# A change to a kernel

A Trainium2 kernel in raw Bass. Each change is traced through the code before it is run; then its result is given, and at the end why.

## The inputs

The reference program's inputs, by name, type and shape:

~~~text
x: float32 [16, 256, 128]
ctx_1024: float32 [16, 64, 128]
L0_attn_gamma: float32 [128]
L0_attn_w_q: float32 [128, 1024]
L0_attn_w_kv: float32 [128, 2048]
L0_attn_null_kv: float32 [16, 4, 64]
L0_attn_q_scale: float32 [64]
L0_attn_k_scale: float32 [64]
L0_attn_w_out: float32 [1024, 128]
L0_xattn_wq: float32 [16, 8, 8]
L0_xattn_bq: float32 [16, 8]
L0_xattn_wk: float32 [16, 8, 8]
L0_xattn_bk: float32 [16, 8]
L0_xattn_wv: float32 [16, 8, 8]
L0_xattn_bv: float32 [16, 8]
L0_xattn_wo: float32 [128, 128]
L0_xattn_bo: float32 [128]
L0_ffn_W1: float32 [8, 512, 128]
L0_ffn_b1: float32 [8, 512]
L0_ffn_W2: float32 [8, 128, 512]
L0_ffn_b2: float32 [8, 128]
~~~

## The kernel

This version passes the check below. Parts that the changes do not touch are left out, as marked.

~~~python
import math
from contextlib import ExitStack
import numpy as np
import concourse.bass as bass
from concourse import mybir
F32 = mybir.dt.float32
F32R = mybir.dt.float32r
ALU = mybir.AluOpType
ACT = mybir.ActivationFunctionType
AX = mybir.AxisListType
P = 128
NB, SEQ = 16, 256
NT = SEQ // P
H, DH = 16, 64
HP = H // 2
HD = H * DH
NULLS = 2
NN = H * NULLS
# ... lines 19 to 27 left out
QK_CHUNKS = 8
V_CHUNKS = 8
V_DVE, V_ACT = (0, 2), (1, 3, 4, 5, 6, 7)
# ... lines 31 to 36 left out
class Steps:
    def __init__(self, sem):
        self.sem, self.n, self.offset = sem, 0, 0
    def mark(self, ins):
        ins.then_inc(self.sem, 1)
        self.n += 1
    def value(self):
        return self.n + self.offset
    def wait(self, eng):
        eng.wait_ge(self.sem, self.value())
    def enter_loop(self, i, per_turn):
        self.offset, self.before, self.per_turn = i * per_turn, self.n, per_turn
# ... lines 49 to 57 left out
def program(nc, x, ctxT, gamma, w_q, w_kv, wqT, wvT, wout, nk, nvT, q_scale, k_scale,
            xwq, xwk, xwv, xbq, xbk, xbv, xwoT, xbo, w1b, w2T, b2, ident_in, dist_in, nullbias_in,
            hmask_in, out):
    with ExitStack() as ctx:
        def sb(name, shape, dt=F32):
            return ctx.enter_context(nc.sbuf_tensor(name, shape, dt))
        def sem(name):
            return ctx.enter_context(nc.semaphore(name))
        psS = [ctx.enter_context(nc.psum_tensor(f"psS{k}", [P, 512], F32)) for k in range(2)]
        psT = [ctx.enter_context(nc.psum_tensor(f"psT{k}", [P, 512], F32)) for k in range(2)]
        psJ = [ctx.enter_context(nc.psum_tensor(f"psJ{k}", [P, 512], F32)) for k in range(2)]
# ... lines 69 to 72 left out
        nullbias = sb("nullbias", [P, NT, NN])
# ... lines 74 to 77 left out
        wqk_hi = sb("wqk_hi", [P, 2 * HD], F32R)
        wqk_lo = sb("wqk_lo", [P, 2 * HD], F32R)
        wn_hi = sb("wn_hi", [P, NN], F32R)
        wn_lo = sb("wn_lo", [P, NN], F32R)
        m_hi = sb("m_hi", [P, H * P], F32R)
        m_lo = sb("m_lo", [P, H * P], F32R)
        null_v = sb("null_v", [NN, P])
        nkrow = sb("nkrow", [NN, 2 * DH])
        nksc = sb("nksc", [NN, 2 * DH])
# ... lines 87 to 104 left out
        qk = [sb(f"qk{t}", [P, 2 * HD]) for t in range(NT)]
# ... lines 106 to 119 left out
        pr = [sb(f"pr{t}", [P, H, P * (t + 1)]) for t in range(NT)]
        nmin = sb("nmin", [P, NT, H])
        nulld = sb("nulld", [P, NT, NN])
        dparts = sb("dparts", [P, NT, H, 1 + NULLS])
        den = sb("den", [P, NT, H])
        rden = sb("rden", [P, NT, H])
        pnn = sb("pnn", [P, NT, NN])
        pnT = sb("pnT", [NN, NT, P])
# ... lines 128 to 147 left out
        LN = ("ln1", "ln2", "ln3", "ln4")
        st = {n: sb(f"{n}_st", [P, NT, 6]) for n in LN}
        mv = {n: sb(f"{n}_mv", [P, NT, 2]) for n in LN}
        ve = {n: sb(f"{n}_ve", [P, NT]) for n in LN}
        lv = {n: sb(f"{n}_lv", [P, NT]) for n in LN}
        sd = {n: sb(f"{n}_sd", [P, NT]) for n in LN}
# ... lines 154 to 165 stand in the diff
        xin_loaded = sem("xin_loaded")
        xres_loaded = sem("xres_loaded")
        ffn_loaded = sem("ffn_loaded")
# ... lines 169 to 171 left out
        m_ready = sem("m_ready")
# ... lines 173 to 195 left out
        dve_step = sem("dve_step")
        kscale_ready = sem("kscale_ready")
        nkssq_ready = sem("nkssq_ready")
        nkrow_ready = sem("nkrow_ready")
        wsplit_ready = sem("wsplit_ready")
        wn_split = sem("wn_split")
        m_split = sem("m_split")
# ... lines 203 to 227 left out
        nkT_copied = sem("nkT_copied")
        kvx_copied = sem("kvx_copied")
# ... lines 230 to 261 left out
        def schedule(eng, iteration, steps=None, per_turn=0):
            for i in range(FIRST):
                iteration(i, i % 2 == 1, (i - 1) // 2)
            with eng.Fori(0, TURNS) as turn:
                if steps:
                    steps.enter_loop(turn, per_turn)
                for half in range(2):
                    iteration(2 * turn + (FIRST + half), half == 1, turn + half)
# ... lines 270 to 273 left out
        def stages(i):
            if isinstance(i, int):
                return i + 2 < NB, i + 1 < NB, i >= 1, i >= 2
            return True, True, True, True
        block = ctx.enter_context(nc.Block())
        @block.sync
# ... lines 280 to 295 stand in the diff
            sp.dma_start(dist[:], dist_in).then_inc(a_loaded, 16)
            sp.dma_start(nullbias[:], nullbias_in).then_inc(a_loaded, 16)
            sp.dma_start(xres[:], x_dram[:, 0]).then_inc(xres_loaded, 16)
            sp.dma_start(ctxT_s, ctxT).then_inc(g_loaded, 16)
            sp.dma_start(hmask[:], hmask_in).then_inc(g_loaded, 16)
            for k, (w, b) in enumerate(((xwq, xbq), (xwk, xbk), (xwv, xbv))):
                sp.dma_start(xw[:, k, :], w).then_inc(g_loaded, 16)
                sp.dma_start(xb[:, k:k + 1], b).then_inc(g_loaded, 16)
            sp.dma_start(xwo[:], xwoT).then_inc(g_loaded, 16)
            sp.dma_start(bo[:], xbo.broadcast_to([P, P])).then_inc(g_loaded, 16)
# ... lines 306 to 310 left out
            def iteration(i, w, g):
# ... lines 312 to 318 left out
                if w and not (isinstance(g, int) and g + 1 >= GROUPS):
# ... lines 320 to 334 left out
        def _(pe):
# ... lines 336 to 338 left out
                    need(pe, *read[bank])
                read[bank] = (read_by, value)
            def split_product(dst, hi, lo, whi, wlo):
# ... lines 342 to 353 stand in the diff
                    r = slice(DH * (h % 2), DH * (h % 2) + DH)
                    mm = pe.matmul(psJ[h % 2][:, NULLS * (h // 2):NULLS * (h // 2 + 1)], wqT_s[r, h // 2, :],
                                   nkT[r, NULLS * h:NULLS * (h + 1)], start=True, stop=True)
                mm.then_inc(wn_ready, 1)
            def merged_values():
                for c in range(H // 4):
                    take(f'J{c % 2}', m_split, c + 1)
                    for j, h in enumerate(score_heads(0, c)):
                        r = slice(DH * (h % 2), DH * (h % 2) + DH)
                        mm = pe.matmul(psJ[c % 2][:, P * j:P * (j + 1)], wvT_s[r, h // 2, :],
                                       wout_s[r, h // 2, :], start=True, stop=True)
                    mm.then_inc(m_ready, 1)
                take('J0', nullv_copied, 1)
                for p in range(HP):
                    mm = pe.matmul(psJ[0][0:NN, 0:P], nvT_s[:, p, :], wout_s[:, p, :],
                                   start=(p == 0), stop=(p == HP - 1))
                mm.then_inc(nullv_ready, 1)
            def context_kv():
                pe.wait_ge(g_loaded, 16 * 10)
                for k in range(4):
                    take(f'J{(k + 1) % 2}', kvx_copied, k + 1)
                    pe.matmul(psJ[(k + 1) % 2][:], xw[:, 1 + k // 2, :], ctxT_s[:, 512 * (k % 2):512 * (k % 2) + 512],
                              start=True, stop=True).then_inc(kvx_ready, 1)
            def xn_turn(n):
                pe.wait_ge(xn_ready, n + 1)
                take('J0', xnT_split, n + 1)
                for t in range(NT):
                    mm = pe.transpose(psJ[0][:, P * t:P * (t + 1)], xn[:, t, :], ident[:])
                mm.then_inc(xnT_ready, 1)
# ... lines 383 to 394 stand in the diff
                    mm = split_product(psJ[0][:, NN * t:NN * (t + 1)], xnT_hi[:, tok], xnT_lo[:, tok],
                                       wn_hi[:], wn_lo[:])
# ... lines 397 to 402 stand in the diff
                    take(f'J{c % 2}', v_copied_dve, len(V_DVE) * n + V_DVE.index(c) + 1)
                tok, col = slice(P * t, P * (t + 1)), slice(512 * j, 512 * (j + 1))
                split_product(psJ[c % 2][:], xnT_hi[:, tok], xnT_lo[:, tok],
                              m_hi[:, col], m_lo[:, col]).then_inc(v_ready, 1)
            def turn_qk(n, c):
                t, half, isk = c // 4, (c // 2) % 2, c % 2
                if half == 0:
                    pe.wait_ge(qk_normed, 2 * NT * n + 2 * t + isk + 1)
                take(f'S{isk}', kT_copied if isk else qT_copied, 2 * NT * n + c // 2 + 1)
                for j in range(4):
                    col = HD * isk + P * (4 * half + j)
                    mm = pe.transpose(psS[isk][:, P * j:P * (j + 1)], qk[t][:, col:col + P], ident[:])
                mm.then_inc(qkT_ready, 1)
            def scores(b, t, c):
# ... lines 417 to 419 left out
                before = 4 * c if t == 0 else H + 2 * c
                k = c % 2
                take(f'S{k}', scores_masked, NT * H * b + before + heads)
                for j, h in enumerate(score_heads(t, c)):
                    r = slice(DH * (h % 2), DH * (h % 2) + DH)
# ... lines 425 to 442 left out
            def weigh_values(b, c):
                t, first = (0, 0) if c < TILE_PC[0] else (1, TILE_PC[0])
                if c == 0:
                    pe.wait_ge(v_copied_dve, len(V_DVE) * (b + 1))
                    pe.wait_ge(v_copied_act, len(V_ACT) * (b + 1))
# ... lines 448 to 455 left out
            def turn_nulls(b, t):
                pe.wait_ge(pnn_ready, NT * b + t + 1)
                take('J1', pnT_copied, NT * b + t + 1)
                pe.transpose(psJ[1][0:NN, 0:P], pnn[:, t, :], ident[:]).then_inc(nullT_ready, 1)
# ... lines 460 to 462 left out
            def x1_turn(b):
                pe.wait_ge(x1_ready, NT * (b + 1))
                take('J1', x1T_copied, b + 1)
                for t in range(NT):
                    mm = pe.transpose(psJ[1][:, P * t:P * (t + 1)], x1[:, t, :], ident[:])
                mm.then_inc(x1T_ready, 1)
            def cross_q(b):
                pe.wait_ge(x1T_copied, b + 1)
                take('J1', xqT_copied, b + 1)
                pe.matmul(psJ[1][:, 0:SEQ], xw[:, 0, :], x1T[:], start=True, stop=True).then_inc(xqT_ready, 1)
            def cross_scores(b, k):
                t, half = k // 2, k % 2
# ... lines 475 to 496 left out
            def turn_ffn(g):
                pe.wait_ge(w12raw_copied, 2 * g + 2)
                take('J1', w12_copied, g + 1)
                for k in range(2):
                    mm = pe.transpose(psJ[1][:, P * k:P * (k + 1)], w12raw[:, k, :], ident[:])
                mm.then_inc(w12_ready, 1)
            def turn_cross_probs(b, k):
                t, half = k // 2, k % 2
# ... lines 505 to 507 left out
                for j in range(4):
                    p = 4 * half + j
                    mm = pe.transpose(psT[half][:, P * j:P * (j + 1)],
                                      xp[t][:, 2 * p:2 * p + 2, :].rearrange("p h k -> p (h k)"), ident[:])
                mm.then_inc(xprobsT_ready, 1)
            def weigh_cross_values(b, k):
                t, half = k // 2, k % 2
                pe.wait_ge(xpT_copied, XC * b + k + 1)
                for j in range(4):
                    mm = pe.matmul(psY[0][:, P * t:P * (t + 1)], xpT[half][:, P * j:P * (j + 1)],
                                   xv[:, 4 * half + j, :], start=(half == 0 and j == 0),
                                   stop=(half == 1 and j == 3))
                mm.then_inc(xpv_done, 1)
            def x2_turn(b):
                pe.wait_ge(x2_ready, b + 1)
                take('J1', x2T_copied, b + 1)
                for t in range(NT):
                    mm = pe.transpose(psJ[1][:, P * t:P * (t + 1)], x2[:, t, :], ident[:])
                mm.then_inc(x2T_ready, 1)
            def feed_forward(b, g):
                pe.wait_ge(x2T_copied, b + 1)
                pe.wait_ge(w12_copied, g + 1)
                pe.wait_ge(y2_added, b + 1)
                for t in range(NT):
# ... lines 532 to 558 stand in the diff
                if c:
                    cross_q(i - 1)
                scores(i, 0, 3)
                if a:
                    project_qk(i + 1, 0)
                for k in range(8):
                    scores(i, 1, k)
                    if a and k < 7:
                        project_qk(i + 1, k + 1)
                if a:
                    project_nulls(i + 1)
# ... lines 570 to 580 left out
                        cross_scores(i - 1, k + 2)
                weigh_values(i, 2)
                if c:
# ... lines 584 to 589 stand in the diff
                turn_probs(i, 5)
                if w:
                    merge_ffn(g)
# ... lines 593 to 605 left out
                for k in range(4):
                    if a:
                        project_v(i + 1, k)
# ... lines 609 to 612 left out
                for k in range(4):
                    if a:
                        turn_qk(i + 1, 2 * k)
                        turn_qk(i + 1, 2 * k + 1)
# ... lines 617 to 642 left out
        def _(dve):
            steps = Steps(dve_step)
            def wait_apart(semaphore, value):
                if not isinstance(value, int):
# ... lines 647 to 649 left out
            def ln_begin(name, src, tiles, count):
                for t in tiles:
                    steps.mark(dve.bn_stats(st[name][:, t, :], src[:, t, :]))
                wait_apart(dve_step, steps.value())
                for t in tiles:
                    steps.mark(dve.bn_aggr(mv[name][:, t, :], st[name][:, t, :]))
                steps.wait(dve)
                a, z = tiles[0], tiles[-1] + 1
                dve.tensor_scalar(ve[name][:, a:z], mv[name][:, a:z, 1], EPS, None, ALU.add).then_inc(var_ready[name], 1)
            def newton(y0, v, tmp, res, half):
                steps.mark(dve.tensor_tensor(tmp, y0, y0, ALU.mult))
                steps.wait(dve)
                steps.mark(dve.scalar_tensor_tensor(out=tmp, in0=tmp, scalar=-half, in1=v, op0=ALU.mult, op1=ALU.mult))
                steps.wait(dve)
                return dve.scalar_tensor_tensor(out=res, in0=tmp, scalar=1.5, in1=y0, op0=ALU.add, op1=ALU.mult)
            def ln_end(name, src, dst, tiles, count):
                dve.wait_ge(seed_ready[name], count)
                a, z = tiles[0], tiles[-1] + 1
                steps.mark(newton(sd[name][:, a:z], ve[name][:, a:z], nw[name][:, a:z], rs[name][:, a:z], 0.5))
                steps.wait(dve)
                for t in tiles:
                    last = dve.tensor_scalar(dst[:, t, :], src[:, t, :], mv[name][:, t, 0:1], rs[name][:, t:t + 1],
                                             ALU.subtract, ALU.mult)
                    if t != tiles[-1]:
# ... lines 674 to 688 stand in the diff
                                                    op0=ALU.mult, op1=ALU.mult))
                steps.wait(dve)
# ... lines 691 to 696 stand in the diff
                steps.mark(dve.scalar_tensor_tensor(out=nkrow[:, 0:DH], in0=nkrow[:, 0:DH], scalar=nkst[:, 5:6],
                                                    in1=nksc[:, 0:DH], op0=ALU.mult, op1=ALU.mult))
                steps.wait(dve)
                dve.tensor_copy(nkrow[:, DH:2 * DH], nkrow[:, 0:DH]).then_inc(nkrow_ready, 1)
            def split_wn():
                dve.wait_ge(wn_ready, 1)
                hi, lo = (w[:].rearrange("p (c r n) -> p c r n", r=2, n=NULLS) for w in (wn_hi, wn_lo))
                ps = [psJ[r][:, 0:NN // 2].rearrange("p (c n) -> p c n", n=NULLS) for r in range(2)]
                for r in range(2):
                    steps.mark(dve.tensor_copy(hi[:, :, r, :], ps[r]))
                steps.wait(dve)
                for r in range(2):
                    last = dve.tensor_tensor(lo[:, :, r, :], ps[r], hi[:, :, r, :].bitcast(F32), ALU.subtract)
# ... lines 710 to 724 stand in the diff
                dve.wait_ge(a_loaded, 32)
                for h, s in enumerate(slopes()):
                    dve.tensor_scalar(alibi[:, h, :], dist[:], float(s), None, ALU.mult).then_inc(alibi_ready, 1)
# ... lines 728 to 732 left out
            def split_xnT(n):
                dve.wait_ge(xnT_ready, n + 1)
                steps.mark(dve.tensor_scalar(xnT_hi[:], psJ[0][:, 0:SEQ], gam[:], None, ALU.mult))
                steps.wait(dve)
                dve.scalar_tensor_tensor(out=xnT_lo[:], in0=psJ[0][:, 0:SEQ], scalar=gam[:],
                                         in1=xnT_hi[:].bitcast(F32), op0=ALU.mult,
                                         op1=ALU.subtract).then_inc(xnT_split, 1)
            def sum_squares(n, t, half):
                dve.wait_ge(qk_squared, 2 * (NT * n + t) + half + 1)
                steps.mark(dve.tensor_reduce(ssq[:, t, H * half:H * (half + 1)],
                                             sq[:, HD * half:HD * (half + 1)].rearrange("p (h d) -> p h d", d=DH),
                                             AX.X, ALU.add))
            def floor_squares(t):
                steps.wait(dve)
                dve.tensor_scalar(ssq[:, t, :], ssq[:, t, :], 1e-24, None, ALU.max).then_inc(ssq_ready, 1)
            def norms(n, t):
                dve.wait_ge(qkseed_ready, NT * n + t + 1)
                newton(seedq[:, t, :], ssq[:, t, :], newt[:, t, :], rn[:, t, :], 0.5 * SEED_SCALE).then_inc(rn_ready, 1)
            def null_scores(n):
                dve.wait_ge(nullraw_copied, n + 1)
                dve.wait_ge(rn_ready, NT * (n + 1))
                steps.mark(dve.tensor_tensor(nullmul[:].rearrange("p t (h n) -> p t h n", n=NULLS),
                                             nullraw[:].rearrange("p t (h n) -> p t h n", n=NULLS),
                                             rn[:, :, 0:H].unsqueeze(3).broadcast_to([P, NT, H, NULLS]), ALU.mult))
                steps.wait(dve)
                steps.mark(dve.tensor_tensor(nullneg[:], nullmul[:], nullbias[:], ALU.add))
                steps.wait(dve)
                steps.mark(dve.tensor_reduce(nullmin[:], nullneg[:].rearrange("p t (h n) -> p t h n", n=NULLS),
                                             AX.X, ALU.min))
                steps.wait(dve)
            def copy_qk(n, c):
                t, j = c // 4, c % 4
                dve.wait_ge(qk_ready, QK_CHUNKS * n + c + 1)
                dve.tensor_copy(qk[t][:, 512 * j:512 * (j + 1)], psJ[c % 2][:]).then_inc(qk_copied_dve, 1)
            def copy_v(n, c):
                dve.wait_ge(v_ready, V_CHUNKS * n + c + 1)
                dve.tensor_copy(val[:, c // 4, 512 * (c % 4):512 * (c % 4) + 512], psJ[c % 2][:]).then_inc(v_copied_dve, 1)
            def copy_qT(n, k):
                t, half = k // 2, k % 2
                dve.wait_ge(qkT_ready, 4 * NT * n + 2 * k + 1)
                dve.tensor_copy(qT[:, 4 * half:4 * half + 4, P * t:P * (t + 1)],
                                psS[0][:].rearrange("p (c k) -> p c k", c=4)).then_inc(qT_copied, 1)
            def mask_scores(b, t, chunks):
                keys = P if t == 0 else SEQ
                for c in chunks:
                    wait_apart(scores_ready, PC * b + (0 if t == 0 else TILE_PC[0]) + c + 1)
                    for j, h in enumerate(score_heads(t, c)):
                        dve.tensor_tensor_reduce(pr[t][:, h, :], psS[c % 2][:, keys * j:keys * (j + 1)],
                                                 alibi[:, h, SEQ - keys:SEQ], 1.0, nullmin[:, t, h:h + 1],
                                                 ALU.add, ALU.min, nmin[:, t, h:h + 1]).then_inc(scores_masked, 1)
            def null_shift(b, t):
                dve.wait_ge(scores_masked, NT * H * b + H * (t + 1))
                dve.tensor_tensor(nulld[:, t, :].rearrange("p (h n) -> p h n", n=NULLS),
                                  nmin[:, t, :].unsqueeze(2).broadcast_to([P, H, NULLS]),
                                  nullneg[:, t, :].rearrange("p (h n) -> p h n", n=NULLS),
                                  ALU.subtract).then_inc(nulld_ready, 1)
            def denominators(b, t):
                dve.wait_ge(pn_ready, NT * b + t + 1)
                steps.mark(dve.tensor_reduce(den[:, t, :], dparts[:, t], AX.X, ALU.add))
                steps.wait(dve)
# ... lines 793 to 811 left out
            def cross_shift(b, k):
                t, half = k // 2, k % 2
                hs = slice(8 * half, 8 * half + 8)
                dve.wait_ge(xscores_ready, XC * b + k + 1)
                s = psS[half][:].rearrange("p (h k) -> p h k", h=8)
                steps.mark(dve.tensor_reduce(xmax[:, t, hs], s, AX.X, ALU.max))
                steps.wait(dve)
                dve.tensor_tensor(xp[t][:, hs, :], s, xmax[:, t, hs].unsqueeze(2).broadcast_to([P, 8, CTX]),
                                  ALU.subtract).then_inc(xs_sub, 1)
            def cross_denominators(b, t):
                dve.wait_ge(xexp_done, NT * b + t + 1)
                steps.mark(dve.tensor_reduce(xden[:, t, :], xp[t][:], AX.X, ALU.add))
                steps.wait(dve)
# ... lines 825 to 835 left out
            def add_h2(b):
                dve.wait_ge(h2_ready, b + 1)
                dve.wait_ge(x2b_ready, b + 1)
                dve.tensor_tensor(r3[:], psY[0][:, 0:SEQ].rearrange("p (t d) -> p t d", t=NT), x2b[:],
                                  ALU.add).then_inc(h2_added, 1)
                dve.wait_ge(h2_added, b + 1)
                ln_begin("ln4", r3, (0, 1), b + 1)
            def ln4_end(b):
                need(dve, stored, 16 * b)
                ln_end("ln4", r3, x3, (0, 1), b + 1).then_inc(x3_ready, 1)
# ... lines 846 to 871 stand in the diff
            ln1_end(1)
# ... lines 873 to 894 stand in the diff
                copy_pT(i, 0)
                if c:
                    cross_shift(i - 1, 0)
# ... lines 898 to 903 left out
                if a:
                    sum_squares(i + 1, 0, 0)
                    sum_squares(i + 1, 0, 1)
                    floor_squares(0)
# ... lines 908 to 916 left out
                if a:
                    norms(i + 1, 0)
                ln2_end(i, 0)
                if a:
                    sum_squares(i + 1, 1, 0)
                copy_pT(i, 10)
                if a:
                    sum_squares(i + 1, 1, 1)
                    floor_squares(1)
# ... lines 926 to 945 left out
                if a:
                    copy_qT(i + 1, 1)
                if c:
                    ln3_end(i - 1)
                if a:
                    copy_qT(i + 1, 2)
                    copy_qT(i + 1, 3)
            schedule(dve, iteration, steps, DVE_STEPS_A_TURN)
            b = NB - 1
            add_h2(b - 1)
            ln4_end(b - 1)
# ... lines 957 to 963 left out
            add_h2(b)
            ln4_end(b)
        @block.scalar
        def _(act):
            steps = Steps(act_step)
            act.preload_act_table_set("natural_log_exp_and_others")
            def rsqrt_seed(v, tmp, res, scale):
                steps.mark(act.activation(tmp, v, ACT.Ln, scale=scale))
                steps.wait(act)
                return act.activation(res, tmp, ACT.Exp, scale=-0.5)
            def ln_seed(name, tiles, count):
# ... lines 975 to 986 stand in the diff
                    act.activation(dst, psJ[(k + 1) % 2][:], ACT.Identity,
                                   bias=xb[:, 1 + k // 2:2 + k // 2]).then_inc(kvx_copied, 1)
            def copy_qk(n, c):
                t, j = c // 4, c % 4
                act.wait_ge(qk_ready, QK_CHUNKS * n + c + 1)
                act.activation(qk[t][:, 512 * j:512 * (j + 1)], psJ[c % 2][:], ACT.Copy).then_inc(qk_copied_act, 1)
            def square_qk(n, t):
                act.wait_ge(qk_copied_act, QK_CHUNKS // 2 * n + 2 * (t + 1))
                act.wait_ge(qk_copied_dve, QK_CHUNKS // 2 * n + 2 * (t + 1))
                need(act, ssq_ready, NT * n + t)
                for half in range(2):
                    col = slice(HD * half, HD * (half + 1))
                    act.activation(sq[:, col], qk[t][:, col], ACT.Square).then_inc(qk_squared, 1)
            def qk_seed(n, t):
                act.wait_ge(ssq_ready, NT * n + t + 1)
                rsqrt_seed(ssq[:, t, :], lnq[:, t, :], seedq[:, t, :], SEED_SCALE).then_inc(qkseed_ready, 1)
            def copy_nullraw(n):
                act.wait_ge(nullraw_ready, n + 1)
                act.activation(nullraw[:].rearrange("p t n -> p (t n)"), psJ[0][:, 0:NT * NN],
                               ACT.Copy).then_inc(nullraw_copied, 1)
            def copy_v(n, c):
                act.wait_ge(v_ready, V_CHUNKS * n + c + 1)
                act.activation(val[:, c // 4, 512 * (c % 4):512 * (c % 4) + 512], psJ[c % 2][:],
                               ACT.Copy).then_inc(v_copied_act, 1)
            def copy_kT(n, k):
                t, half = k // 2, k % 2
                act.wait_ge(qkT_ready, 4 * NT * n + 2 * k + 2)
                act.activation(kT[:, 4 * half:4 * half + 4, P * t:P * (t + 1)],
                               psS[1][:].rearrange("p (c k) -> p c k", c=4), ACT.Copy,
                               scale=kscale[:]).then_inc(kT_copied, 1)
            def exponentials(b, t, chunks):
                for c in chunks:
                    for j, h in enumerate(score_heads(t, c)):
                        act.wait_ge(scores_masked, NT * H * b + H * t + len(score_heads(t, c)) * c + j + 1)
                        act.activation(pr[t][:, h, :], pr[t][:, h, :], ACT.Exp, bias=nmin[:, t, h:h + 1], scale=-1.0,
                                       accum_out=dparts[:, t, h, 0:1]).then_inc(exp_done, 1)
# ... lines 1023 to 1026 left out
            def copy_pnT(b, t):
                act.wait_ge(nullT_ready, NT * b + t + 1)
                act.activation(pnT[:, t, :], psJ[1][0:NN, 0:P], ACT.Copy).then_inc(pnT_copied, 1)
# ... lines 1030 to 1033 left out
            def copy_x1T(b):
                act.wait_ge(x1T_ready, b + 1)
                act.activation(x1T[:], psJ[1][:, 0:SEQ], ACT.Copy).then_inc(x1T_copied, 1)
            def copy_xqT(b):
                act.wait_ge(xqT_ready, b + 1)
                act.activation(xqT[:], psJ[1][:, 0:SEQ], ACT.Identity, bias=xb[:, 0:1]).then_inc(xqT_copied, 1)
# ... lines 1040 to 1042 left out
            def copy_xv(b, c):
                act.wait_ge(xv_ready, 2 * b + c + 1)
                act.activation(xv[:, 4 * c:4 * c + 4, :].rearrange("p c d -> p (c d)"), psJ[c][:],
                               ACT.Copy).then_inc(xv_copied, 1)
            def copy_w12raw(g):
                act.wait_ge(w12raw_ready, g + 1)
                act.activation(w12raw[:, 0, :], psJ[0][:, 0:P], ACT.Copy).then_inc(w12raw_copied, 1)
                act.activation(w12raw[:, 1, :], psJ[0][:, P:P + 1].broadcast_to([P, P]), ACT.Identity,
                               bias=b2s[:]).then_inc(w12raw_copied, 1)
            def copy_w12(g):
                act.wait_ge(w12_ready, g + 1)
                act.activation(w12[:].rearrange("p a d -> p (a d)"), psJ[1][:, 0:2 * P], ACT.Copy).then_inc(w12_copied, 1)
            def copy_xpT(b, k):
                act.wait_ge(xprobsT_ready, XC * b + k + 1)
                need(act, xpv_done, XC * b + k - 1)
                act.activation(xpT[k % 2][:], psT[k % 2][:], ACT.Copy).then_inc(xpT_copied, 1)
            def copy_x2T(b):
# ... lines 1060 to 1094 stand in the diff
                if a:
                    copy_qk(i + 1, 0)
# ... lines 1097 to 1102 stand in the diff
                if a:
                    copy_nullraw(i + 1)
                copy_pnT(i, 0)
# ... lines 1106 to 1108 left out
                if a:
                    square_qk(i + 1, 0)
                copy_pT(i, 3)
                if c:
# ... lines 1113 to 1118 stand in the diff
                if w:
                    copy_w12raw(g)
                copy_pT(i, 5)
                if a:
                    square_qk(i + 1, 1)
# ... lines 1124 to 1129 left out
                if a:
                    qk_seed(i + 1, 1)
                if d:
                    ln_seed("ln1", (0, 1), i + 3)
# ... lines 1134 to 1136 left out
                ln_seed("ln2", (1,), NT * i + 2)
                if c:
                    copy_xpT(i - 1, 2)
                if a:
                    copy_v(i + 1, 1)
                if c:
                    copy_xpT(i - 1, 3)
                if a:
                    copy_v(i + 1, 3)
                    copy_kT(i + 1, 0)
                    copy_v(i + 1, 4)
# ... lines 1148 to 1170 left out
            ln_seed("ln3", (0, 1), NB)
            copy_x2T(b)
            ln_seed("ln4", (0, 1), NB)
        @block.gpsimd
        def _(pool):
            def norm_qk(n, t):
                pool.wait_ge(rn_ready, NT * n + t + 1)
                for k in range(2):
                    v = qk[t][:, HD * k:HD * (k + 1)].rearrange("p (h d) -> p h d", d=DH)
                    pool.tensor_tensor(v, v, rn[:, t, H * k:H * (k + 1)].unsqueeze(2).broadcast_to([P, H, DH]),
                                       ALU.mult).then_inc(qk_normed, 1)
            def norm_probs(b, t):
                pool.wait_ge(exp_done, NT * H * b + H * (t + 1))
                pool.wait_ge(rden_ready, NT * b + t + 1)
                heads = 4 if t == 0 else 2
                for c in range(TILE_PC[t]):
                    hs = slice(heads * c, heads * (c + 1))
                    pool.tensor_tensor(pr[t][:, hs, :], pr[t][:, hs, :],
                                       rden[:, t, hs].unsqueeze(2).broadcast_to([P, heads, P * (t + 1)]),
                                       ALU.mult).then_inc(probs_normed, 1)
            def norm_cross(b):
                for t in range(NT):
                    pool.wait_ge(xrden_ready, NT * b + t + 1)
                    pool.tensor_tensor(xp[t][:], xp[t][:], xrden[:, t, :].unsqueeze(2).broadcast_to([P, XH, CTX]),
                                       ALU.mult).then_inc(xprobs_normed, 1)
            def spread_context(b):
                mask = hmask[:].unsqueeze(2).broadcast_to([P, XH, CTX])
                if isinstance(b, int):
# ... lines 1199 to 1204 stand in the diff
                need(pool, xv_ready, 2 * b)
                pool.tensor_tensor(vexp[:], mask, vTx[:, col].unsqueeze(1).broadcast_to([P, XH, CTX]),
                                   ALU.mult).then_inc(vexp_ready, 1)
            def x1_plus_bias(b):
                pool.wait_ge(x1_ready, NT * (b + 1))
                need(pool, y2_added, b)
                pool.tensor_tensor(x1b[:], x1[:], bo[:].unsqueeze(1).broadcast_to([P, NT, P]),
                                   ALU.add).then_inc(x1b_ready, 1)
            def x2_plus_bias(b, g):
                pool.wait_ge(x2_ready, b + 1)
                pool.wait_ge(w12_copied, g + 1)
# ... lines 1216 to 1223 stand in the diff
                d, a, c, e = stages(i)
                norm_probs(i, 0)
                norm_probs(i, 1)
# ... lines 1227 to 1240 left out
def kernel(x, ctx_1024, L0_attn_gamma, L0_attn_w_q, L0_attn_w_kv, L0_attn_null_kv, L0_attn_q_scale,
# ... lines 1242 to 1245 left out
    def pairs(w):
        return w.reshape(HP, P, w.shape[1]).transpose(1, 0, 2)
# ... lines 1248 to 1253 left out
    w_q, w_kv, w_out = np.asarray(L0_attn_w_q), np.asarray(L0_attn_w_kv), np.asarray(L0_attn_w_out)
# ... lines 1255 to 1261 left out
    nullbias = (null_dist * slopes()[None, None, :, None]).reshape(NT, P, NN).transpose(1, 0, 2)
# ... lines 1263 to 1300 left out
~~~

## The check

Each version is built for the chip and then run in the instruction-level simulator with its race detector on. The run must end, and the outputs must be finite and agree with the reference within bounds. A version can fail by a data race, a semaphore race, a deadlock, NaN or inf, wrong values, a read of memory that it has not written, or a refusal by the build. The simulator fills memory that was never written with NaN and refuses most reads of bytes that still belong to an earlier tile.

## Change 1, to the kernel above

~~~diff
--- before.py
+++ after.py
@@ -154,12 +154,14 @@
         nw = {n: sb(f"{n}_nw", [P, NT]) for n in LN}
         rs = {n: sb(f"{n}_rs", [P, NT]) for n in LN}
         wqk_raw = pr[1][:, 0:8, :].rearrange("p h k -> p (h k)")
-        wqT_s = qk[0][:, 0:HD].rearrange("p (c d) -> p c d", c=HP)
-        wvT_s = qk[0][:, HD:2 * HD].rearrange("p (c d) -> p c d", c=HP)
-        wout_s = qk[1][:, 0:HD].rearrange("p (c d) -> p c d", c=HP)
-        nvT_s = qk[1][:, HD:HD + HP * NN].rearrange("p (c n) -> p c n", c=HP)
+        wvT_s, wout_s = (pr[1][:, 8 + 4 * k:12 + 4 * k, :].rearrange("p h k -> p (h k)")
+                         .rearrange("p (c d) -> p c d", c=HP) for k in range(2))
+        wqT_s = pr[0][:, 0:8, :]
+        nvT_s = pr[0][:, 8:10, :].rearrange("p h k -> p (h k)").rearrange("p (c n) -> p c n", c=HP)
         ctxT_s = xp[0][:].rearrange("p h k -> p (h k)")
+        w_loaded = sem("w_loaded")
         c_loaded = sem("c_loaded")
+        n_loaded = sem("n_loaded")
         h_loaded = sem("h_loaded")
         a_loaded = sem("a_loaded")
         g_loaded = sem("g_loaded")
@@ -280,16 +282,16 @@
         def _(sp):
             sp.dma_start(xin[:], x_dram[:, 0]).then_inc(xin_loaded, 16)
             sp.dma_start(ident[:], ident_in).then_inc(c_loaded, 16)
+            sp.dma_start(wqk_raw[:, 0:HD], w_q).then_inc(w_loaded, 16)
             sp.dma_start(gam[:], gamma).then_inc(c_loaded, 16)
-            sp.dma_start(wqk_raw[:, 0:HD], w_q).then_inc(c_loaded, 16)
-            sp.dma_start(wqk_raw[:, HD:2 * HD], w_kv[:, 0:HD]).then_inc(c_loaded, 16)
+            sp.dma_start(wqk_raw[:, HD:2 * HD], w_kv[:, 0:HD]).then_inc(w_loaded, 16)
+            sp.dma_start(nkrow[:, 0:DH], nk).then_inc(n_loaded, 16)
+            sp.dma_start(nksc[:, 0:DH], q_scale.rearrange("d a -> a d").broadcast_to([NN, DH])).then_inc(n_loaded, 16)
+            sp.dma_start(nksc[:, DH:2 * DH], k_scale.rearrange("d a -> a d").broadcast_to([NN, DH])).then_inc(n_loaded, 16)
+            sp.dma_start(wqT_s, wqT).then_inc(h_loaded, 16)
             for half in range(2):
                 sp.dma_start(qks2[half * DH:(half + 1) * DH, 0:1], q_scale).then_inc(c_loaded, 16)
                 sp.dma_start(qks2[half * DH:(half + 1) * DH, 1:2], k_scale).then_inc(c_loaded, 16)
-            sp.dma_start(nkrow[:, 0:DH], nk).then_inc(h_loaded, 16)
-            sp.dma_start(nksc[:, 0:DH], q_scale.rearrange("d a -> a d").broadcast_to([NN, DH])).then_inc(h_loaded, 16)
-            sp.dma_start(nksc[:, DH:2 * DH], k_scale.rearrange("d a -> a d").broadcast_to([NN, DH])).then_inc(h_loaded, 16)
-            sp.dma_start(wqT_s, wqT).then_inc(h_loaded, 16)
             sp.dma_start(wvT_s, wvT).then_inc(h_loaded, 16)
             sp.dma_start(wout_s, wout).then_inc(h_loaded, 16)
             sp.dma_start(nvT_s, nvT).then_inc(h_loaded, 16)
@@ -342,12 +344,13 @@
                 pe.matmul(dst, hi, whi, start=True, stop=False)
                 pe.matmul(dst, hi, wlo, start=False, stop=False)
                 return pe.matmul(dst, lo, whi, start=False, stop=True)
-            def null_keys():
-                pe.wait_ge(c_loaded, 16 * 8)
+            def turn_null_keys():
                 pe.wait_ge(nkrow_ready, 1)
                 take('J0', nkT_copied, 1)
                 pe.transpose(psJ[0][:, 0:NN], nkrow[:], ident[0:NN, 0:NN]).then_inc(nkT_ready, 1)
-                pe.wait_ge(h_loaded, 16 * 7)
+            def merged_nulls():
+                pe.wait_ge(nkT_copied, 1)
+                pe.wait_ge(h_loaded, 16 * 4)
                 take('J0', wn_split, 1)
                 take('J1', wn_split, 1)
                 for h in list(range(0, H, 2)) + list(range(1, H, 2)):
@@ -383,12 +386,16 @@
             def project_qk(n, c):
                 if c == 0:
                     pe.wait_ge(xnT_split, n + 1)
+                if isinstance(n, int) and n == 0 and c < 4:
+                    pe.wait_ge(wsplit_ready, c + 1)
                 t, j = c // 4, c % 4
                 take(f'J{c % 2}', qk_copied_dve if c % 2 else qk_copied_act, QK_CHUNKS // 2 * n + c // 2 + 1)
                 tok, col = slice(P * t, P * (t + 1)), slice(512 * j, 512 * (j + 1))
                 split_product(psJ[c % 2][:], xnT_hi[:, tok], xnT_lo[:, tok],
                               wqk_hi[:, col], wqk_lo[:, col]).then_inc(qk_ready, 1)
             def project_nulls(n):
+                if isinstance(n, int) and n == 0:
+                    pe.wait_ge(wn_split, 1)
                 take('J0', nullraw_copied, n + 1)
                 for t in range(NT):
                     tok = slice(P * t, P * (t + 1))
@@ -397,6 +404,8 @@
                 mm.then_inc(nullraw_ready, 1)
             def project_v(n, c):
                 t, j = c // 4, c % 4
+                if isinstance(n, int) and n == 0 and c < 4:
+                    pe.wait_ge(m_split, 2 * (c // 2) + 2)
                 if c in V_ACT:
                     take(f'J{c % 2}', v_copied_act, len(V_ACT) * n + V_ACT.index(c) + 1)
                 else:
@@ -532,27 +541,30 @@
                     mm = pe.matmul(psY[0][:, P * t:P * (t + 1)], x2T[:, P * t:P * (t + 1)], w12[:, 0, :],
                                    start=True, stop=True)
                 mm.then_inc(h2_ready, 1)
-            null_keys()
+            pe.wait_ge(c_loaded, 16 * 6)
             xn_turn(0)
-            pe.wait_ge(wsplit_ready, 1)
-            pe.wait_ge(wn_split, 1)
+            for c in range(4):
+                project_qk(0, c)
+            turn_null_keys()
+            for c in range(4, QK_CHUNKS):
+                project_qk(0, c)
+            merged_nulls()
+            project_nulls(0)
             merged_values()
-            context_kv()
-            for c in range(QK_CHUNKS):
-                project_qk(0, c)
-            project_nulls(0)
-            for c in range(V_CHUNKS):
+            for c in range(4):
                 project_v(0, c)
-            for c in range(4 * NT):
-                turn_qk(0, c)
+            for k in range(4):
+                turn_qk(0, 2 * k)
+                turn_qk(0, 2 * k + 1)
+                project_v(0, 4 + k)
             def iteration(i, w, g):
                 d, a, c, e = stages(i)
                 read['J0'], read['J1'] = (v_copied_act, len(V_ACT) * (i + 1) - 1), (v_copied_act, len(V_ACT) * (i + 1))
                 read['S0'], read['S1'] = (qT_copied, 2 * NT * (i + 1)), (kT_copied, 2 * NT * (i + 1))
                 scores(i, 0, 0)
+                if c:
+                    x1_turn(i - 1)
                 scores(i, 0, 1)
-                if c:
-                    x1_turn(i - 1)
                 if a:
                     xn_turn(i + 1)
                 scores(i, 0, 2)
@@ -584,6 +596,8 @@
                     cross_values(i - 1, 0)
                 weigh_values(i, 3)
                 weigh_nulls(i, 0)
+                if not c:
+                    context_kv()
                 turn_probs(i, 4)
                 if c:
                     cross_values(i - 1, 1)
@@ -674,15 +688,18 @@
                         steps.mark(last)
                 return last
             def scale_rows():
-                dve.wait_ge(c_loaded, 16 * 8)
+                dve.wait_ge(c_loaded, 16 * 6)
                 dve.scalar_tensor_tensor(out=kscale[:], in0=qks2[:, 0:1], scalar=-ATTN_SCALE * SEED_SCALE,
                                          in1=qks2[:, 1:2], op0=ALU.mult, op1=ALU.mult).then_inc(kscale_ready, 1)
-            def split_wqk():
-                steps.mark(dve.tensor_copy(wqk_hi[:], wqk_raw))
-                steps.wait(dve)
-                dve.tensor_tensor(wqk_lo[:], wqk_raw, wqk_hi[:].bitcast(F32), ALU.subtract).then_inc(wsplit_ready, 1)
-            def norm_null_keys():
-                dve.wait_ge(h_loaded, 16 * 7)
+            def split_wqk(c):
+                dve.wait_ge(w_loaded, 16 * (c // 2 + 1))
+                col = slice(512 * c, 512 * (c + 1))
+                steps.mark(dve.tensor_copy(wqk_hi[:, col], wqk_raw[:, col]))
+                steps.wait(dve)
+                dve.tensor_tensor(wqk_lo[:, col], wqk_raw[:, col], wqk_hi[:, col].bitcast(F32),
+                                  ALU.subtract).then_inc(wsplit_ready, 1)
+            def null_squares():
+                dve.wait_ge(n_loaded, 16 * 3)
                 steps.mark(dve.tensor_tensor(nksq[:], nkrow[:, 0:DH], nkrow[:, 0:DH], ALU.mult))
                 steps.mark(dve.scalar_tensor_tensor(out=nksc[:, 0:DH], in0=nksc[:, 0:DH],
                                                     scalar=-ATTN_SCALE * SEED_SCALE, in1=nksc[:, DH:2 * DH],
@@ -691,6 +708,7 @@
                 steps.mark(dve.tensor_reduce(nkst[:, 0:1], nksq[:], AX.X, ALU.add))
                 steps.wait(dve)
                 dve.tensor_scalar(nkst[:, 1:2], nkst[:, 0:1], 1e-24, None, ALU.max).then_inc(nkssq_ready, 1)
+            def norm_null_keys():
                 dve.wait_ge(nkseed_ready, 1)
                 steps.mark(newton(nkst[:, 3:4], nkst[:, 1:2], nkst[:, 4:5], nkst[:, 5:6], 0.5 * SEED_SCALE))
                 steps.wait(dve)
@@ -710,15 +728,15 @@
                     if r == 0:
                         steps.mark(last)
                 last.then_inc(wn_split, 1)
-            def split_m():
-                for c in range(H // 4):
-                    dve.wait_ge(m_ready, c + 1)
-                    hi, lo = (m[:].rearrange("p (c r d) -> p c r d", r=2, d=P)[:, 4 * (c // 2):4 * (c // 2) + 4, c % 2, :]
-                              for m in (m_hi, m_lo))
-                    ps = psJ[c % 2][:].rearrange("p (c d) -> p c d", d=P)
-                    steps.mark(dve.tensor_copy(hi, ps))
-                    steps.wait(dve)
-                    dve.tensor_tensor(lo, ps, hi.bitcast(F32), ALU.subtract).then_inc(m_split, 1)
+            def split_m(c):
+                dve.wait_ge(m_ready, c + 1)
+                hi, lo = (m[:].rearrange("p (c r d) -> p c r d", r=2, d=P)[:, 4 * (c // 2):4 * (c // 2) + 4, c % 2, :]
+                          for m in (m_hi, m_lo))
+                ps = psJ[c % 2][:].rearrange("p (c d) -> p c d", d=P)
+                steps.mark(dve.tensor_copy(hi, ps))
+                steps.wait(dve)
+                dve.tensor_tensor(lo, ps, hi.bitcast(F32), ALU.subtract).then_inc(m_split, 1)
+            def copy_null_v():
                 dve.wait_ge(nullv_ready, 1)
                 dve.tensor_copy(null_v[:], psJ[0][0:NN, 0:P]).then_inc(nullv_copied, 1)
             def make_alibi():
@@ -846,26 +864,38 @@
             ln1_begin(0)
             scale_rows()
             ln1_end(0)
-            split_wqk()
+            split_wqk(0)
+            split_xnT(0)
+            split_wqk(1)
+            null_squares()
+            split_wqk(2)
+            copy_qk(0, 1)
+            split_wqk(3)
             norm_null_keys()
+            copy_qk(0, 3)
+            copy_qk(0, 5)
+            copy_qk(0, 7)
+            for half in range(2):
+                sum_squares(0, 0, half)
+            floor_squares(0)
             split_wn()
-            split_xnT(0)
-            split_m()
-            make_alibi()
-            for c in range(1, QK_CHUNKS, 2):
-                copy_qk(0, c)
-            sum_squares(0, 0, 0)
-            sum_squares(0, 0, 1)
-            floor_squares(0)
+            norms(0, 0)
+            split_m(0)
+            for half in range(2):
+                sum_squares(0, 1, half)
+            floor_squares(1)
+            split_m(1)
+            norms(0, 1)
+            split_m(2)
+            split_m(3)
+            copy_null_v()
+            dve.wait_ge(a_loaded, 32)
+            null_scores(0)
             for c in V_DVE:
                 copy_v(0, c)
-            norms(0, 0)
-            sum_squares(0, 1, 0)
-            sum_squares(0, 1, 1)
-            floor_squares(1)
-            norms(0, 1)
-            null_scores(0)
-            for k in range(2 * NT):
+            copy_qT(0, 0)
+            make_alibi()
+            for k in range(1, 2 * NT):
                 copy_qT(0, k)
             dve.wait_ge(alibi_ready, H)
             ln1_begin(1)
@@ -873,22 +903,20 @@
             def iteration(i, w, g):
                 d, a, c, e = stages(i)
                 need(dve, probsT_ready, PC * (i - 1) + TILE_PC[0])
-                mask_scores(i, 0, (0,))
-                if e:
-                    add_h2(i - 2)
-                mask_scores(i, 0, (1,))
+                mask_scores(i, 0, (0, 1))
                 if a:
                     split_xnT(i + 1)
-                mask_scores(i, 0, (2,))
-                if e:
-                    ln4_end(i - 2)
-                mask_scores(i, 0, (3,))
+                mask_scores(i, 0, (2, 3))
                 null_shift(i, 0)
                 need(dve, probsT_ready, PC * i)
                 for k in range(8):
                     mask_scores(i, 1, (k,))
+                    if e and k == 1:
+                        add_h2(i - 2)
                     if a and k % 2 == 0:
                         copy_qk(i + 1, k + 1)
+                    if e and k == 3:
+                        ln4_end(i - 2)
                     if k == 3:
                         denominators(i, 0)
                 null_shift(i, 1)
@@ -975,12 +1003,14 @@
                 act.wait_ge(var_ready[name], count)
                 a, z = tiles[0], tiles[-1] + 1
                 rsqrt_seed(ve[name][:, a:z], lv[name][:, a:z], sd[name][:, a:z], 1.0).then_inc(seed_ready[name], 1)
-            def null_keys():
+            def null_keys_seed():
                 act.wait_ge(nkssq_ready, 1)
                 rsqrt_seed(nkst[:, 1:2], nkst[:, 2:3], nkst[:, 3:4], SEED_SCALE).then_inc(nkseed_ready, 1)
+            def copy_nkT():
                 act.wait_ge(nkT_ready, 1)
                 act.activation(nkT[:], psJ[0][:, 0:NN], ACT.Copy).then_inc(nkT_copied, 1)
             def context_kv():
+                act.wait_ge(g_loaded, 16 * 10)
                 for k in range(4):
                     act.wait_ge(kvx_ready, k + 1)
                     dst = (kTx, vTx)[k // 2][:, 512 * (k % 2):512 * (k % 2) + 512]
@@ -1060,35 +1090,29 @@
                 act.wait_ge(x2T_ready, b + 1)
                 act.activation(x2T[:], psJ[1][:, 0:SEQ], ACT.Copy).then_inc(x2T_copied, 1)
             ln_seed("ln1", (0, 1), 1)
-            null_keys()
-            act.wait_ge(c_loaded, 16 * 8)
-            act.wait_ge(kscale_ready, 1)
-            act.wait_ge(g_loaded, 16 * 10)
-            context_kv()
             copy_qk(0, 0)
+            null_keys_seed()
             copy_qk(0, 2)
+            copy_nkT()
             copy_qk(0, 4)
             copy_qk(0, 6)
+            square_qk(0, 0)
+            qk_seed(0, 0)
             copy_nullraw(0)
-            square_qk(0, 0)
-            for c in V_ACT[:2]:
-                copy_v(0, c)
-            qk_seed(0, 0)
             square_qk(0, 1)
-            for c in V_ACT[2:]:
-                copy_v(0, c)
             qk_seed(0, 1)
+            copy_v(0, 1)
+            copy_v(0, 3)
+            act.wait_ge(kscale_ready, 1)
             for k in range(2 * NT):
                 copy_kT(0, k)
+                copy_v(0, 4 + k)
             ln_seed("ln1", (0, 1), 2)
             def iteration(i, w, g):
                 d, a, c, e = stages(i)
-                exponentials(i, 0, (0,))
-                if e:
-                    ln_seed("ln4", (0, 1), i - 1)
                 if c:
                     copy_x1T(i - 1)
-                exponentials(i, 0, (1,))
+                exponentials(i, 0, (0, 1))
                 if c:
                     copy_xqT(i - 1)
                 exponentials(i, 0, (2, 3))
@@ -1097,6 +1121,8 @@
                 null_exponentials(i, 0)
                 for k in range(8):
                     exponentials(i, 1, (k,))
+                    if e and k == 2:
+                        ln_seed("ln4", (0, 1), i - 1)
                     if a and k % 2 and k < 7:
                         copy_qk(i + 1, k + 1)
                 null_exponentials(i, 1)
@@ -1113,6 +1139,8 @@
                     copy_xv(i - 1, 0)
                     cross_exponentials(i - 1, 1)
                     copy_xv(i - 1, 1)
+                else:
+                    context_kv()
                 if a:
                     qk_seed(i + 1, 0)
                 ln_seed("ln2", (0,), NT * i + 1)
@@ -1199,6 +1227,8 @@
                     col = slice(CTX * b, CTX * (b + 1))
                 else:
                     col = bass.ds(CTX * b, CTX)
+                if isinstance(b, int) and b == 0:
+                    pool.wait_ge(kvx_copied, 4)
                 need(pool, xscores_ready, XC * b)
                 pool.tensor_tensor(kexp[:], mask, kTx[:, col].unsqueeze(1).broadcast_to([P, XH, CTX]),
                                    ALU.mult).then_inc(kexp_ready, 1)
@@ -1216,8 +1246,6 @@
                 need(pool, h2_added, b)
                 pool.tensor_tensor(x2b[:], x2[:], w12[:, 1:2, :].broadcast_to([P, NT, P]),
                                    ALU.add).then_inc(x2b_ready, 1)
-            pool.wait_ge(g_loaded, 16 * 10)
-            pool.wait_ge(kvx_copied, 4)
             norm_qk(0, 0)
             norm_qk(0, 1)
             def iteration(i, w, g):
~~~

### Trace

1. Hunks in order.
 - Aliases: `wvT_s`, `wout_s` move to `pr[1]` heads 8-15, `wqT_s` and `nvT_s` to `pr[0]` heads 0-9. New semaphores `w_loaded`, `n_loaded`.
 - SP: the two `wqk_raw` loads signal `w_loaded`, three null-key loads `n_loaded`, four weight loads `h_loaded`, six small ones `c_loaded`.
 - PE: `null_keys` is split in two. `project_qk`, `project_nulls` and `project_v` gain waits for n == 0. The prologue is reordered, `x1_turn` comes earlier, and `context_kv` (J0/J1) runs in iteration 0.
 - DVE: `split_wqk(c)` in 512-column chunks, `null_squares`, `split_m(c)`, `copy_null_v`, a new prologue order, and `add_h2`/`ln4_end` inside the k loop.
 - ACT: prologue reordered, `context_kv` in iteration 0, ln4 seed at k == 2.
 - Pool: the opening waits become `kvx_copied` 4 inside `spread_context(0)`.

2. Shapes. `wqk_raw` is 8*256 = 2048 columns = 2*HD. Each of `wvT_s` and `wout_s` is 4*256 = 1024 = 8*128. `wqT_s` is [P, 8, 128], and `nvT_s` is 2*128 = 256 = 8*32. The five views are disjoint inside `pr[1]` (16*256) and `pr[0]` (16*128).

3. Could the scores overwrite weights still being read? `mask_scores(0, 0, ...)` writes `pr[0]` on DVE after `split_wn` waited `wn_ready` and `copy_null_v` waited `nullv_ready`. `pr[1]` weights were read before `m_ready` 4 and `nullv_ready`, which DVE also waited. `wqk_raw` is read by DVE, and the `wsplit_ready` increments reach PE before any score. Those waits close it.

4. Load counts. `c_loaded`: ident, gam and 4 of `qks2` = 6, matching `16 * 6`. `h_loaded`: wqT, wvT, wout, nvT = 4, matching `16 * 4`. `n_loaded`: 3, matching `16 * 3`. `g_loaded` keeps 1+1+6+2 = 10. All these waits ask for the full total, so which transfer finishes first does not matter to them.

5. `w_loaded` differs. SP issues `sp.dma_start(wqk_raw[:, 0:HD], w_q).then_inc(w_loaded, 16)`, then gam, then `sp.dma_start(wqk_raw[:, HD:2 * HD], w_kv[:, 0:HD]).then_inc(w_loaded, 16)`. Nothing printed between them waits. The consumer is `dve.wait_ge(w_loaded, 16 * (c // 2 + 1))`: c = 0, 1 wait for 16, c = 2, 3 for 32. Is 16 necessarily the first load?

6. Both transfers can be in flight together. The Trainium skill's DMA page says completion is not FIFO per issuing engine, that each participating engine adds its own 1, and that two in-flight DMAs sharing a semaphore can satisfy a wait meant for the first; it asks for one semaphore per in-flight slot. Value 16 may be, say, 12 from `w_q` and 4 from `w_kv`, or all 16 from `w_kv`. `split_wqk(0)` would then read `wqk_raw[:, 0:512]` before it has landed. Does an earlier DVE wait cover it? `scale_rows` waits `c_loaded` 96, six other DMAs, which does not prove `w_q` finished. `ln1_begin(0)` concerns `xin`. Neither orders it. So one wait can be met by increments of two unordered transfers. Only the c = 2, 3 waits at 32 are sound.

7. Deadlock in the prologue? PE `project_qk(0, 0)` needs `wsplit_ready` 1 and `xnT_split` 1. c = 2 needs `wsplit_ready` 3 and `qk_copied_act` 1; c = 3 needs 4 and `qk_copied_dve` 1. DVE runs split 0, xnT, split 1, `null_squares`, split 2, `copy_qk(0, 1)`, split 3: each is reachable. `norm_null_keys` needs `nkseed_ready`, which ACT gives after `copy_qk(0, 0)`. `turn_null_keys` takes J0 after `qk_copied_act` 2; ACT then runs `copy_nkT`, freeing J0 for c = 4. It advances.

8. Next, `merged_nulls` needs `qk_copied_act` 4 and `qk_copied_dve` 4. DVE finishes 5 and 7, then squares; ACT has done 4, 6, `square_qk(0, 0)`. `split_wn` gives `wn_split`, `project_nulls` gives `nullraw_ready`, ACT copies, and J0 is free for `merged_values`. `split_m(0)` precedes `sum_squares(0, 1, ...)`, whose squares ACT issues after `copy_nullraw(0)`. No cycle appears.

9. `project_v(0, c)` for c = 0, 1 waits `m_split` 2, covering columns 0-1023; c = 2, 3 waits 4, covering 1024-2047. `split_m` writes halves by c // 2 with parity c % 2, so the counts match. ACT copies 1, 3, then 4 to 7 in `V_ACT` order; the final values, J0 5 and J1 6, equal the iteration's reset of `read`.

10. `turn_qk` alternates with `project_v(0, 4 + k)`. ACT interleaves `copy_kT(0, k)` and `copy_v(0, 4 + k)`; DVE copies V 0 and 2 before qT 0. S0 at the second turn waits `qT_copied` 1, issued before `make_alibi`. This advances.

11. `context_kv` in iteration 0: J1, J0, J1, J0, each with `kvx_copied`. The first takes wait on earlier readers; the nullraw and pnT(0) copies stand earlier on ACT. `ctxT_s` in `xp[0]` is first overwritten by `cross_shift(0, ...)` in iteration 1, behind `xscores_ready` from PE. `xb` is read by ACT after its `g_loaded` 160; Pool's `hmask` read follows `kvx_copied` 4. Pool's `bo` read waits for `x1_ready` of tile 1. The calls linking that to PE's `g_loaded` wait are partly left out.

12. `add_h2` at k == 1 and `ln4_end` at k == 3: ACT seeds after `exponentials(i, 1, (2,))`, which DVE masks before k == 3, so no cycle. `denominators(i, 0)` and the later cross stages still follow on DVE, so cross values in `psY[0]` come after the read, through `cross_shift`, the normalisation and `xpT_copied`.

13. Weighing: aliases, banks and order hold where printed. The sole finding is the partial wait on `w_loaded` with two transfers outstanding. It is met almost at once, at `split_wqk(0)`, and the ambiguity exists on every schedule because no instruction separates the two increments. The possible stale read of `wqk_raw` follows from it. Forecast: a semaphore race on `w_loaded`.

Verdict before the run: it fails with a semaphore race (chance of passing: 13 in 100).

### Result

The version passed the check.

## Why change 1 passed

A near version failed with a data race:

~~~text
RaceCondition: Single-core race (core 0)
READ(nullbias) without proper synchronization with prior op WRITE(nullbias) that updates a_loaded to 32, but this READ only waited on a_loaded >= 0. The prior op is SDMA packets on HWDGE queue of SP (qSPDynamicHW) engines 0,1,2,3,4,5,6,7,8,9,10,11,12,13,14,15 (#17 on engine 0).
Prior Instruction I-69 :  SP DMACopy out=[dt.float32@nullbias_set:[[64, 128], [1, 64]]] in=[dt.float32@nullbias_in_set:[[64, 128], [1, 64]]] queue=qSPDynamicHW mode=Copy oob_is_err=True cce_op=AluOpType.bypass single_packet=False ant_dge_precooked=True  update:S[a_loaded]+=16
[cut]
~~~

From that version to this one:

~~~diff
--- before.py
+++ after.py
@@ -890,4 +890,5 @@
             split_m(3)
             copy_null_v()
+            dve.wait_ge(a_loaded, 32)
             null_scores(0)
             for c in V_DVE:
~~~

The place that could most easily have broken is the read of `nullbias`. `null_scores(0)` adds it on DVE: `dve.tensor_tensor(nullneg[:], nullmul[:], nullbias[:], ALU.add)`. In the kernel before the change, `make_alibi()` ran earlier in the DVE prologue, and its `dve.wait_ge(a_loaded, 32)` covered that read as well as `dist`. The new order puts `null_scores(0)` ahead of `make_alibi()`, so that protection now comes too late. The added `dve.wait_ge(a_loaded, 32)` directly before `null_scores(0)` restores it.

The count is right: `dist` and `nullbias` each add 16 to `a_loaded`, so 32 is the full total.

The near version differs only in lacking that line. Its message names the pair: the SP DMA that writes `nullbias` and raises `a_loaded` to 32, against a read that "only waited on a_loaded >= 0". The waits inside `null_scores`, on `nullraw_copied` and `rn_ready`, say nothing about that load.

The deciding rule comes from the message and agrees with the Trainium skill's DMA page: a reader of data that an SP DMA loads needs the completion semaphore at its full count, unless a full wait on later-issued DMAs of the same queue, on all the engines that moved the data, already orders the data.

The trace in hindsight. No step visited `nullbias`. Step 4 recounted the load semaphores but omitted `a_loaded`, and step 10 passed `make_alibi` without asking what its wait had covered.

Step 6 caused the wrong forecast. It said `scale_rows`' wait on `c_loaded` 96 "does not prove `w_q` finished". That wait needs both pairs of `qks2` loads, issued on SP after both `wqk_raw` loads. Each has 64 partitions, so k = 16. The skill's DMA page says an engine's semaphore increment lands only after every earlier write from that engine. Full `c_loaded` therefore implies that both `wqk_raw` halves have landed, and `scale_rows()` precedes `split_wqk(0)`. Step 6's "all 16 from `w_kv`" ignores the same rule. A shared `w_loaded` is ambiguous alone, but not after that wait; the simulator flagged nothing here, which settles nothing about the chip. Step 13's certainty falls with it.

To carry over. When a prologue is reordered, list every buffer that a moved call's wait covered for later calls on the same engine, and check each still has a wait before its first read. Before calling a shared DMA semaphore ambiguous, check whether an earlier full wait on later-issued DMAs of the same queue, with k = 16 for all of them as here, already shows that the transfers and their increments have landed.
